# A change to a kernel

A Trainium2 kernel in raw Bass. Each change is traced through the code before it is run; then its result is given, and at the end why.

## The inputs

From the reference program:

~~~python
kernel_name = 'mk_audio_tower_d1_tok_audfeat512_r4_6028d5'
~~~

The reference program's inputs, by name, type and shape:

~~~text
x: float32 [8, 375, 128]
L0_tok_W: float32 [128, 640]
L0_tok_b: float32 [128]
L0_tok_gamma: float32 [128]
L0_tok_beta: float32 [128]
L0_attn_in_proj_w: float32 [512, 128]
L0_attn_x_proj_w: float32 [33, 256]
L0_attn_dt_w: float32 [256, 1]
L0_attn_dt_b: float32 [256]
L0_attn_conv_w: float32 [256, 1, 3]
L0_attn_conv_b: float32 [256]
L0_attn_A_log: float32 [256, 16]
L0_attn_D_param: float32 [256]
L0_attn_out_w: float32 [128, 256]
L0_attn_ln_g: float32 [256]
L0_attn_ln_b: float32 [256]
L0_ffn_w1: float32 [64, 128, 256]
L0_ffn_b1: float32 [64, 256]
L0_ffn_w2: float32 [64, 256, 128]
L0_ffn_b2: float32 [64, 128]
L0_ffn_router_w: float32 [128, 64]
L0_ffn_router_b: float32 [64]
~~~

## The kernel

This version passes the check below. Parts that the changes do not touch are left out, as marked.

~~~python
import math
from contextlib import ExitStack
import numpy as np
import concourse.bass as bass
from concourse import mybir
F32 = mybir.dt.float32
F16 = mybir.dt.float16
BF16 = mybir.dt.bfloat16
ALU = mybir.AluOpType
ACT = mybir.ActivationFunctionType
AX = mybir.AxisListType
P = 128
SEQS, FRAMES, DIM = 8, 375, 128
TAPS = 5
T = FRAMES - TAPS + 1
TOKENS = SEQS * T
INNER, HALVES = 256, 2
STATES = 16
EXPERTS, HIDDEN, TOPK = 64, 256, 42
EPS = 1e-5
BIAS = 32
# ... lines 22 to 26 left out
PASSES = 6
WIDE = -(-TOKENS // PASSES)
PAD = PASSES * WIDE - TOKENS
FULL_TILES = WIDE // P
PART = WIDE - FULL_TILES * P
# ... lines 32 to 35 left out
GROUP = 8
GROUPS = EXPERTS // GROUP
# ... lines 38 to 40 left out
EARLY = 2
TOWER_IN = 16 * 13
FIRST_IN = 16 * 5
XSCALE, WSCALE = 16.0, 16.0
CSCALE = 1024.0
# ... lines 46 to 53 left out
def done(turn):
    return turn + 1 + BIAS
def build(nc, x, tok_w, tok_b, gamma, beta, in_w, xproj_w, dt_w, dt_b, conv_w, conv_b, a_log, d_par,
          out_w, ln_g, ln_b, w1, b1, w2, b2, router_w, router_b, out):
    with ExitStack() as kept:
        def keep(name, shape, dt=F32):
            return kept.enter_context(nc.sbuf_tensor(name, shape, dt))
        hT = keep("hT", [P, TOKENS + PAD])
        ident = keep("ident", [P, P])
# ... lines 63 to 65 left out
        comb = keep("comb", [P, TOKENS + PAD], F16)
# ... lines 67 to 138 left out
def clear(nc, sems):
    nums = sorted(s.num for s in sems)
    first = nums[0]
    for at, num in enumerate(nums):
        if at + 1 == len(nums) or nums[at + 1] != num + 1:
            nc.gpsimd.sem_clear(range(first, num + 1))
            first = nums[min(at + 1, len(nums) - 1)]
    nc.all_engine_barrier()
def whole(nc, hT, ident, ones_ln, x_hi, x_lo, comb, consts, early, setup, dt_row, tower_in,
          loaded, first_in, w1, w2, out, begin):
    sems = []
    with ExitStack() as ctx:
# ... lines 151 to 155 left out
        def bank(name, shape=(P, 512)):
# ... lines 157 to 160 left out
        vec, rb, out_gT, out_bias, rw_neg, ones_row, ones_inner, eps, root_at, ln_scale, b2_hi, b2_lo, sel = (
# ... lines 162 to 203 left out
        yb, cen2, sq2 = (sb(n, [P, HALVES, T]) for n in ("yb", "cen2", "sq2"))
        yz, yn = yb, cen2
        rs2, cen3, sq3, rs3, xn3, lnv, step_2, r0_2, r0sq_2 = (
# ... lines 207 to 209 left out
        top, ssum, srec, wsum, wrec = (sb(n, [P, 3]) for n in ("top", "ssum", "srec", "wsum", "wrec"))
# ... lines 211 to 221 left out
        BUFS = 4
        W_GROUP = 4 * GROUP_COLS
        w_all = late("w_all", [P, GROUPS * W_GROUP], F16)
        m = [late(f"m{i}", [P, HALVES, WIDE]) for i in range(BUFS)]
        m_hi = [late(f"m_hi{i}", [P, HALVES, WIDE], F16) for i in range(BUFS)]
        m_lo = [late(f"m_lo{i}", [P, HALVES, WIDE], F16) for i in range(BUFS)]
        o_T = late("o_T", [P, WIDE])
        o_rows = late("o_rows", [P, FULL_TILES + 1, P])
        pair = [bank(f"pair{i}", (P, 2 * 512)) for i in range(2)]
        ysum = [bank(f"ysum{i}") for i in range(HALVES)]
# ... lines 232 to 240 stand in the diff
        z_bank, xp_bank, out_bank = post[:, HALVES * P:2 * HALVES * P], ysum[0], ysum[1]
        first_mean = [conv[0], conv[2]]
        first_x = [[conv[1], conv[3]], [ysum[0], ysum[1]]]
        first_z = [[conv[0], post], [post, pre]]
# ... lines 245 to 247 left out
        def sem(name):
            sems.append(ctx.enter_context(nc.semaphore(name)))
            return sems[-1]
        x_in = [sem(f"x_in{i}") for i in range(4)]
        w_in, vecs_in = sem("w_in"), sem("vecs_in")
        ident_ready, ones_ready = sem("ident_ready"), sem("ones_ready")
        flipped, flip_copied = sem("flipped"), sem("flip_copied")
        conv_ready, conv_out, stats_ready = sem("conv_ready"), sem("conv_out"), sem("stats_ready")
        bn_vector, bn_scalar = sem("bn_vector"), sem("bn_scalar")
        MOMENTS, VEPS, BN_PRODUCT, BN_STEP, BN_RSTD, BN_GAIN = range(1, 7)
        BN_LN, BN_R0, BN_R0SQ = range(1, 4)
        scaled, normed = sem("scaled"), sem("normed")
        xp_zeroed, pick_made, pick_ready = (sem(n) for n in ("xp_zeroed", "pick_made", "pick_ready"))
        tap_rows_ready, rw_ready = sem("tap_rows_ready"), sem("rw_ready")
        eps_ready, waited = sem("eps_ready"), sem("waited")
        zero_ready, a_capped_ready, a_exp_ready, a_neg_ready = (
            sem(n) for n in ("zero_ready", "a_capped_ready", "a_exp_ready", "a_neg_ready"))
        in_flipped, xp_flipped, out_flipped = sem("in_flipped"), sem("xp_flipped"), sem("out_flipped")
        in_copied, xp_copied, out_copied = sem("in_copied"), sem("xp_copied"), sem("out_copied")
        bias_summed, bias_ready = sem("bias_summed"), sem("bias_ready")
        pe_events = {n: sem(n) for n in (
# ... lines 269 to 271 left out
        act_events = {n: sem(n) for n in (
# ... lines 273 to 276 left out
        dve_events = {n: sem(n) for n in (
# ... lines 278 to 286 left out
        ev = {**pe_events, **act_events, **dve_events, **pool_events, **sp_events}
        def tokens(buf, b, at=0, n=T, parts=slice(0, P)):
# ... lines 289 to 297 left out
        def rsqrt_scalar(act, i, b, var):
# ... lines 299 to 302 left out
            if i == 3:
                act.activation(r0[i][:], lnv[:], ACT.Exp, scale=-0.5, bias=ln_scale[:]).then_inc(ev[f"r0_steps{i}"], 1)
            else:
                act.activation(r0[i][:], lnv[:], ACT.Exp, scale=-0.5).then_inc(ev[f"r0_steps{i}"], 1)
# ... lines 307 to 309 left out
        def rsqrt_vector(dve, i, b, var):
            dve.wait_ge(ev[f"r0_squared{i}"], done(b))
            dve.wait_ge(ev[f"rs{i}_ready"], done(b - 1))
            dve.scalar_tensor_tensor(out=step[i][:], in0=var, scalar=EPS, in1=r0sq[i][:],
                                     op0=ALU.add, op1=ALU.mult).then_inc(ev[f"vr_ready{i}"], 1)
        def newton_step(act, i, b):
            act.wait_ge(ev[f"vr_ready{i}"], done(b))
            act.activation(step[i][:], step[i][:], ACT.Identity, scale=-0.5, bias=root_at[:]).then_inc(ev[f"step_ready{i}"], 1)
        def make_root(eng, i, b, free, at):
            eng.wait_ge(ev[f"step_ready{i}"], done(b))
            eng.wait_ge(ev[free], at)
            eng.tensor_tensor(rs[i][:], step[i][:], r0[i][:], ALU.mult).then_inc(ev[f"rs{i}_ready"], 1)
        WHEN = {
# ... lines 323 to 326 left out
            "z_in1": 29, "raw3": 31, "silu": 31, "sum_up": 5, "gate": 4, "mean2": 6, "center2": 8, "sq2": 9,
            "var2": 8, "rsqrt2_scalar": 10, "rsqrt2_vector": 12, "newton2": 12, "root2": 11, "norm2": 12, "out_proj": 14, "residual": 17,
            "mean3": 15, "center3": 19, "sq3": 17, "var3": 19, "rsqrt3_scalar": 20, "rsqrt3_vector": 23, "newton3": 23, "root3": 24,
            "norm3": 24, "logits": 26, "x_high": 28, "x_low": 30, "top": 29, "exp": 26, "probs": 30, "exp_again": 29,
            "drop1": 31, "drop2": 32, "drop3": 33, "weights": 34, "cw_high": 33, "cw_low": 32, "comb_flip": 33, "comb_out": 34,
# ... lines 332 to 345 stand in the diff
            bank = in_bank(b)
            if hit(at, "mean1"):
                pe.wait_ge(normed, b + 1)
                if b == 2:
# ... lines 350 to 352 left out
                pe.matmul(bank[:, 0:T], ones_ln[:], tokens(hT, b), start=True, stop=True).then_inc(ev["mean1"], 1)
            if hit(at, "var1"):
                pe.wait_ge(ev["sq1_ready"], done(b))
                pe.matmul(bank[:, 0:T], ones_ln[:], sq1[:], start=True, stop=True).then_inc(ev["var1"], 1)
# ... lines 357 to 365 left out
            for h in range(HALVES):
                if hit(at, f"z_in{h}"):
                    pe.wait_ge(ev["raw_ready"], done(4 * b + 1 + h))
                    pe.matmul(bank[:, 0:T], z_T[:, h, :], xn1[:, 1:T + 1], start=True, stop=True).then_inc(ev["z_ready"], 1)
# ... lines 370 to 388 left out
        def in_scalar(act, b, at):
            bank = in_bank(b)
# ... lines 391 to 455 left out
        def in_vector(dve, b, at):
            bank = in_bank(b)
# ... lines 458 to 504 left out
            eng.tensor_tensor(yz[:], yb[:], zg[b % 3][:], ALU.mult).then_inc(ev["gated"], 1)
# ... lines 506 to 532 left out
        def sum_states(pe, b, s):
# ... lines 534 to 541 left out
            last.then_inc(ev["summed"], 1)
            if s == NS - 1:
                pe.wait_ge(ev["summed"], done(n))
# ... lines 545 to 556 left out
        def decays(act, b, s):
# ... lines 558 to 561 left out
            for h in range(HALVES):
                last = act.activation(dA[s % DEEP][:, h, 1:T], delta[q][:, h, 1:T], ACT.Exp, scale=a_neg[:, h, s:s + 1])
            last.then_inc(ev["dA_ready"], 1)
        def early_scalar(act, b, at):
            if hit(at, "early_high") and b < EARLY * SPLITS:
                if b == 0:
                    act.wait_ge(out_copied, 2)
                    act.wait_ge(bias_ready, 1)
# ... lines 570 to 577 stand in the diff
                grp, layer, i = b // SPLITS, b % SPLITS // 2, b % 2
                pool.wait_ge(early_scaled, b + 1)
                pool.tensor_tensor(split_part(1, grp, layer, i), staged(layer, i), split_part(0, grp, layer, i), ALU.subtract
                                   ).then_inc(early_lo, 1)
        def scan_scalar(act, b, s, beside):
            if s + AHEAD < NS:
                decays(act, b, s + AHEAD)
            elif b + 1 < SEQS:
# ... lines 586 to 593 left out
        def scan_vector(dve, b, s, beside):
# ... lines 595 to 600 left out
            dve.tensor_tensor(by_half, dx[q][:], by_half, ALU.mult).then_inc(ev["bx_ready"], 1)
# ... lines 602 to 610 left out
        def scan_gpsimd(pool, b, s, beside):
# ... lines 612 to 614 left out
            pool.wait_ge(ev[f"c_in{s % DEEP}"], 16 * (NS // DEEP * b + s // DEEP + 1) + BIAS)
            pool.wait_ge(ev["summed"], done(n - HC_DEEP))
# ... lines 617 to 619 left out
        def post_tensor(pe, b, at, when=WHEN):
            if hit(at, "mean2", when):
                pe.wait_ge(ev["gated"], done(b))
                if b == 0:
                    pe.wait_ge(ev["raw_ready"], done(4 * 2 + 3))
                pe.wait_ge(ev["comb_ready"], done(b - 1))
                for h in range(HALVES):
                    last = pe.matmul(post[:, 0:T], ones_inner[:], yz[:, h, :], start=(h == 0), stop=(h == 1))
                last.then_inc(ev["mean2"], 1)
            if hit(at, "var2", when):
                pe.wait_ge(ev["sq2_ready"], done(b))
                for h in range(HALVES):
                    last = pe.matmul(post[:, 0:T], ones_inner[:], sq2[:, h, :], start=(h == 0), stop=(h == 1))
                last.then_inc(ev["var2"], 1)
            if hit(at, "out_proj", when):
                pe.wait_ge(ev["yn_ready"], done(b))
                for h in range(HALVES):
                    last = pe.matmul(post[:, 0:T], out_gT[:, h, :], yn[:, h, :], start=(h == 0), stop=(h == 1))
                last.then_inc(ev["proj_ready"], 1)
            if hit(at, "mean3", when):
                pe.wait_ge(ev["h_ready"], done(b))
                pe.matmul(post[:, 0:T], ones_ln[:], tokens(hT, b), start=True, stop=True).then_inc(ev["mean3"], 1)
            if hit(at, "var3", when):
                pe.wait_ge(ev["sq3_ready"], done(b))
                pe.matmul(post[:, 0:T], ones_ln[:], sq3[:], start=True, stop=True).then_inc(ev["var3"], 1)
            if hit(at, "logits", when):
                pe.wait_ge(ev["xn3_ready"], done(b))
                for i, at in enumerate(ROUTE_AT):
                    pe.matmul(post[:, i * EXPERTS:(i + 1) * EXPERTS], xn3[:, at:at + P], rw_neg[:], start=True, stop=False)
                    last = pe.matmul(post[:, i * EXPERTS:(i + 1) * EXPERTS], ones_row[:], rb[:], start=False, stop=True)
                last.then_inc(ev["logits_ready"], 1)
            if hit(at, "comb_flip", when):
                pe.wait_ge(ev["cw_ready"], done(b))
                for i, at in enumerate(ROUTE_AT):
                    last = pe.transpose(post[:, at:at + P], cw[:, i, :, :].rearrange("p a e -> p (a e)"), ident[:])
                last.then_inc(ev["comb_flipped"], 1)
        def post_scalar(act, b, at, when=WHEN):
# ... lines 657 to 703 left out
        def post_vector(dve, b, at, when=WHEN):
# ... lines 705 to 752 left out
            if hit(at, "weights", when):
# ... lines 754 to 762 left out
                dve.scalar_tensor_tensor(out=cw[:, :, 0, :], in0=wm[:], scalar=CSCALE, in1=over_experts(wrec[:]),
                                         op0=ALU.mult, op1=ALU.mult).then_inc(ev["cw_big_ready"], 1)
        def post_gpsimd(pool, b, at, when=WHEN):
            if hit(at, "gate", when):
                make_gate(pool, b)
            if hit(at, "root2", when):
                make_root(pool, 2, b, "yn_ready", done(b - 1))
            if hit(at, "norm2", when):
                make_norm2(pool, b)
            if hit(at, "root3", when):
                make_root(pool, 3, b, "xn3_ready", done(b - 1))
            if hit(at, "norm3", when):
                make_norm3(pool, b)
            if hit(at, "x_low", when):
                pool.wait_ge(ev["xhi_ready"], done(b))
                pool.tensor_tensor(tokens(x_lo, b), xn3[:], tokens(x_hi, b), ALU.subtract).then_inc(ev["xlo_ready"], 1)
            if hit(at, "cw_low", when):
                pool.wait_ge(ev["cw_hi_ready"], done(b))
                pool.tensor_tensor(cw[:, :, 1, :], cw[:, :, 0, :], cw_hi[:], ALU.subtract).then_inc(ev["cw_ready"], 1)
        def steps(eng, in_stage, dt_stage, scan_stage, post_stage, b, early_stage=None):
            for s in range(NS):
                def beside(half):
# ... lines 785 to 797 left out
                    if b + 2 < SEQS:
                        in_stage(eng, b + 2, at)
                    if early_stage:
                        early_stage(eng, b, at)
                scan_stage(eng, b, s, beside)
# ... lines 803 to 810 stand in the diff
                eng.sem_inc(ev[name], BIAS + UNUSED.get(name, 0))
        def first_center(dve, b, cen):
            dve.wait_ge(ev["mean1"], done(b))
            dve.tensor_tensor(cen, tokens(hT, b), first_mean[b][:, 0:T], ALU.subtract).then_inc(ev["cen1_ready"], 1)
        def first_rsqrt_scalar(act, b, r0, r0sq):
# ... lines 816 to 818 left out
            act.activation(r0[:], lnv[:], ACT.Exp, scale=-0.5).then_inc(ev["r0_steps1"], 1)
            act.wait_ge(ev["r0_steps1"], done(2 * b + 1))
            act.activation(r0sq[:], r0[:], ACT.Square).then_inc(ev["r0_squared1"], 1)
        def first_norm(dve, b, cen, r0, r0sq, step, rs, xn):
            dve.wait_ge(ev["r0_squared1"], done(b))
            dve.scalar_tensor_tensor(out=step[:], in0=first_mean[b][:, 0:T], scalar=EPS, in1=r0sq[:],
                                     op0=ALU.add, op1=ALU.mult).then_inc(ev["vr_ready1"], 1)
            dve.wait_ge(ev["vr_ready1"], done(b))
            dve.scalar_tensor_tensor(out=rs[:], in0=step[:], scalar=-3.0, in1=r0[:],
                                     op0=ALU.add, op1=ALU.mult).then_inc(ev["rs1_ready"], 1)
            dve.wait_ge(ev["rs1_ready"], done(b))
            dve.scalar_tensor_tensor(out=xn[:, 1:T + 1], in0=cen, scalar=-0.5, in1=rs[:],
                                     op0=ALU.mult, op1=ALU.mult).then_inc(ev["xn1_ready"], 1)
# ... lines 832 to 841 left out
            last.then_inc(ev["xc_ready"], 1)
        def first_silu_z(act, b):
            for h in range(HALVES):
                act.wait_ge(ev["z_ready"], done(2 * b + h))
# ... lines 846 to 852 stand in the diff
        b2_hi_ready, b2_ready = sem("b2_hi_ready"), sem("b2_ready")
        up_ready = [sem(f"up{h}_ready") for h in range(HALVES)]
        cast_ready, gelu_done, m_ready = sem("cast_ready"), sem("gelu_done"), sem("m_ready")
        hi_ready, down_done = sem("hi_ready"), sem("down_done")
        lo_ready = {"dve": sem("dve_lo_ready"), "pool": sem("pool_lo_ready")}
        o_ready, o_flipped, rows_ready, stored = (
# ... lines 859 to 864 stand in the diff
        LAYERS = 2
        SPLITS = 2 * LAYERS
        def weight(part, layer, grp, j, h):
            return w_all[:, bass.ds(W_GROUP * grp + (2 * part + layer) * GROUP_COLS + (HALVES * j + h) * P, P)]
        def span(buf, b):
            return buf[:, bass.ds(b * WIDE, WIDE)]
        def wait_lo(eng, group, j):
            who = LO_ON[j % GROUP]
            per = LO_ON.count(who)
            eng.wait_ge(lo_ready[who], done(per * group + LO_ON[:j].count(who)))
        def wait_split(pe, grp, count):
            if grp < EARLY:
# ... lines 877 to 944 stand in the diff
                act.wait_ge(up_ready[h], done(n))
                act.activation(m[j % BUFS][:, h, :], up_bank[j % 2][h][:, 0:WIDE], ACT.Gelu, scale=1 / (XSCALE * WSCALE),
                               bias=b1_T[:, bass.ds(BLOCKS * grp + HALVES * j + h, 1)]).then_inc(gelu_done, 1)
        def high(act, n, j):
# ... lines 949 to 966 stand in the diff
                high(act, n, GROUP - 1)
        def staged(layer, i):
            return stage[i][:].rearrange("p (c k) -> p k c", k=BLOCKS) if layer == 0 else stage[i][:]
        def split_part(part, grp, layer, i):
            at = W_GROUP * grp + (2 * part + layer) * GROUP_COLS
# ... lines 972 to 1054 stand in the diff
        X_GROUPS, W_GROUPS = -(-ROW_TILES // 4), -(-TAPS // 4)
        LOAD_TILES = [(0, 4), (4, 12), (12, ROW_TILES - 1)]
        block = ctx.enter_context(nc.Block())
        @block.sync
        def _(sp):
            start(sp, sp_events)
            sp.dma_start(wrow[:], tok_w).then_inc(w_in, 16)
            for i, (a, z) in enumerate(LOAD_TILES):
# ... lines 1063 to 1067 left out
            for dst, src, into in later_loads:
                sp.dma_start(dst, src).then_inc(into, 16)
            def load(g, layer, i):
# ... lines 1071 to 1073 left out
                else:
                    sp.wait_ge(split_lo, at - 1 - EARLY * SPLITS)
                sp.dma_start(*weight_load(stage, w1, w2, g, layer, i)).then_inc(stage_in[i], 16)
            for b in range(SEQS):
# ... lines 1078 to 1080 left out
                sp.wait_ge(ev["c_stored"], 16 * (b + 1) + BIAS)
                for s in range(NS):
                    n = NS * b + s
                    sp.wait_ge(ev["hc_ready"], done(n - DEEP))
                    sp.dma_start(cs[s % DEEP][:], c_rows[q][s:s + 1, :].broadcast_to([P, T])).then_inc(ev[f"c_in{s % DEEP}"], 16)
# ... lines 1086 to 1088 left out
            sp.sem_inc(stored, BIAS)
# ... lines 1090 to 1092 left out
            def store(b, last_rows):
                sp.wait_ge(rows_ready, done(b))
                sp.dma_start(out_tokens[bass.ds(b * WIDE, FULL_TILES * P), :].rearrange("(n p) d -> p n d", p=P),
                             o_rows[:, 0:FULL_TILES, :]).then_inc(stored, 16)
# ... lines 1097 to 1103 left out
        def _(pool):
            start(pool, pool_events)
            pool.memset(ident[:], 0.0).then_inc(ident_ready, 1)
# ... lines 1107 to 1134 left out
            for i in range(2):
                pool.wait_ge(sel_made, i + 1)
                pool.affine_select(out=sel_raw[:], in_=sel_raw[:], compare_op=ALU.not_equal, fill=SELSCALE,
                                   base=-(EXPERTS - 1) - EXPERTS * i, pattern=[[1, EXPERTS]], channel_multiplier=1
                                   ).then_inc(sel_made, 1)
            pool.wait_ge(sel_made, 3)
            UNITS = P // GROUP
            for a, z in ((0, GROUP), (GROUP, EXPERTS)):
                pool.tensor_copy(sel[:, a * UNITS:z * UNITS].rearrange("p (e r) -> p e r", r=UNITS),
                                 sel_raw[:, a:z].unsqueeze(2).broadcast_to([P, z - a, UNITS])).then_inc(sel_ready, 1)
            for buf in (x_hi, x_lo, comb, hT):
# ... lines 1146 to 1152 stand in the diff
            start(pe, pe_events)
            for sm in (*up_ready, cast_ready, down_done, o_flipped):
                pe.sem_inc(sm, BIAS)
            pe.wait_ge(ident_ready, 2)
            pe.wait_ge(w_in, 16)
            for g in range(W_GROUPS):
                for k in range(4 * g, min(4 * g + 4, TAPS)):
                    last = pe.transpose(flip[g % 2][:, k % 4, :], wrow[:, k * DIM:(k + 1) * DIM], ident[:])
# ... lines 1161 to 1199 left out
            for b in range(2):
                pe.wait_ge(normed, b + 1)
                pe.matmul(first_mean[b][:, 0:T], ones_ln[:], tokens(hT, b), start=True, stop=True).then_inc(ev["mean1"], 1)
# ... lines 1203 to 1232 left out
                cast_states(pe, 0, st)
            run(pe, in_tensor, dt_tensor, scan_tensor, post_tensor)
            pe.wait_ge(sel_ready, 2)
            pe.wait_ge(b2_ready, 1)
            pe.wait_ge(padded, 4)
# ... lines 1238 to 1251 stand in the diff
        def _(act):
            start(act, act_events)
            for sm in (gelu_done, hi_ready, rows_ready):
                act.sem_inc(sm, BIAS)
            act.preload_act_table_set("natural_log_exp_and_others")
            for g in range(W_GROUPS):
                n = min(4, TAPS - 4 * g)
                act.wait_ge(flipped, g + 1)
                act.copy(wT[:, 4 * g:4 * g + n, :], flip[g % 2][:, 0:n, :]).then_inc(flip_copied, 1)
# ... lines 1261 to 1276 left out
            act.activation(bn_r0[:], bn_log[:], ACT.Exp, scale=-0.5).then_inc(bn_scalar, 1)
# ... lines 1278 to 1288 left out
            act.copy(z_T[:], z_bank.rearrange("p (n e) -> p n e", e=P)).then_inc(in_copied, 1)
# ... lines 1290 to 1297 left out
            act.wait_ge(first_in, FIRST_IN)
            act.copy(b2_hi[:], b2_in[:]).then_inc(b2_hi_ready, 1)
# ... lines 1300 to 1307 left out
            dt_scalar(act, 0, "dt_exp")
            dt_scalar(act, 0, "dt_rec")
            dt_scalar(act, 0, "dt_squares")
            act.wait_ge(a_neg_ready, 1)
# ... lines 1312 to 1327 stand in the diff
            for sm in (m_ready, lo_ready["dve"], o_ready):
                dve.sem_inc(sm, BIAS)
            dve.memset(xp_T[:], 0.0).then_inc(xp_zeroed, 1)
            for b in range(SEQS):
                if b == 5:
                    dve.wait_ge(tower_in, TOWER_IN)
                    for i in range(3):
                        for h in range(HALVES):
                            last = dve.tensor_scalar(tap_rows[:, i, h, :], in_rows[:, h, :], taps[:, h, i:i + 1], None, ALU.mult)
                    last.then_inc(tap_rows_ready, 1)
                    dve.tensor_scalar(a_capped[:], a_raw[:], A_LOG_CAP, None, ALU.min).then_inc(a_capped_ready, 1)
                    dve.tensor_scalar(rw_neg[:], rw[:], -1 / XSCALE, None, ALU.mult).then_inc(rw_ready, 1)
                dve.wait_ge(conv_out, b + 1)
                dve.bn_stats(stats[:, b, :], hT[:, b * T:(b + 1) * T]).then_inc(stats_ready, 1)
            dve.wait_ge(stats_ready, SEQS)
            dve.bn_aggr(mv[:], stats[:].rearrange("p b s -> p (b s)")).then_inc(bn_vector, 1)
            dve.wait_ge(bn_vector, MOMENTS)
            dve.tensor_scalar(veps[:], mv[:, 1:2], EPS, None, ALU.add).then_inc(bn_vector, 1)
            dve.wait_ge(bn_scalar, BN_R0SQ)
            dve.wait_ge(bn_vector, VEPS)
            dve.tensor_tensor(bn_step[:], bn_r0sq[:], veps[:], ALU.mult).then_inc(bn_vector, 1)
            dve.wait_ge(bn_vector, BN_PRODUCT)
            dve.tensor_scalar(bn_step[:], bn_step[:], -0.5, 1.5, ALU.mult, ALU.add).then_inc(bn_vector, 1)
            dve.wait_ge(bn_vector, BN_STEP)
            dve.tensor_tensor(rstd[:], bn_step[:], bn_r0[:], ALU.mult).then_inc(bn_vector, 1)
            dve.wait_ge(bn_vector, BN_RSTD)
            dve.wait_ge(vecs_in, 48)
            dve.tensor_tensor(gain[:], rstd[:], vecs[:, 1:2], ALU.mult).then_inc(bn_vector, 1)
            dve.wait_ge(bn_vector, BN_GAIN)
            def scale_bn(b):
                at = hT[:, b * T:(b + 1) * T]
                dve.tensor_scalar(at, at, mv[:, 0:1], gain[:, 0:1], ALU.subtract, ALU.mult).then_inc(scaled, 1)
# ... lines 1360 to 1382 left out
            dve.tensor_scalar(a_neg[:], a_exp[:], -1.0, None, ALU.mult).then_inc(a_neg_ready, 1)
# ... lines 1384 to 1387 left out
            dve.tensor_tensor(b2_lo[:], b2_in[:], b2_hi[:], ALU.subtract).then_inc(b2_ready, 1)
            dt_vector(dve, 0, "b_c_rest")
            dt_vector(dve, 0, "b_c_low")
            make_dt_s(dve, 0)
            make_series(dve, 0, 0)
# ... lines 1393 to 1407 stand in the diff
        "L0_ffn_router_w", "L0_ffn_router_b"]
_COLUMNS = ["L0_tok_b", "L0_tok_gamma", "L0_tok_beta", "L0_attn_dt_b", "L0_attn_conv_b", "L0_attn_D_param",
            "L0_attn_ln_g", "L0_attn_ln_b"]
def kernel(**inputs):
# ... lines 1412 to 1430 left out
~~~

## The check

Each version is built for the chip and then run in the instruction-level simulator with its race detector on. The run must end, and the outputs must be finite and agree with the reference within bounds. A version can fail by a data race, a semaphore race, a deadlock, NaN or inf, wrong values, a read of memory that it has not written, or a refusal by the build. The simulator fills memory that was never written with NaN and refuses most reads of bytes that still belong to an earlier tile. The race detector takes semaphore waits and drains, with what follows from them, as order. Queue order serves between TensorE's matmuls and transposes, except in the row-tile case below; on another engine it does not order a compute instruction's write after an earlier compute instruction's read, whatever the distance. It also counts as data races, when nothing orders them, two engines on one PSUM bank and 32-partition quadrant, reads included; two matmuls from different row tiles of one tiling mode into one bank and quadrant; and two Pool instructions in which different Q7 cores both read or both write the same 16 partitions, the cores being counted from each operand's start partition. A wait on an engine's compute instruction covers its earlier compute instructions. Most reads of SBUF or PSUM bytes last written under another tensor's name are refused, padding included.

## Change 1, to the kernel above

~~~diff
--- before.py
+++ after.py
@@ -232,9 +232,10 @@
         pre = bank("pre")
         post = bank("post")
         up_bank = [[pair[j][:, h * 512:(h + 1) * 512] for h in range(HALVES)] for j in range(2)]
-        cast = [pre, ysum[0]]
+        cast = [post, pre]
         y = ysum[1]
-        turned = post
+        turned = ysum[0]
+        opening_y = [ysum[1], ysum[0]]
         flip = [ysum[i][:].rearrange("p (a b) -> p a b", b=P) for i in range(2)]
         conv = [pair[i // 2][:, i % 2 * 512:(i % 2 + 1) * 512] for i in range(4)]
         tap_banks = [pre[:, 0:HALVES * P], pre[:, HALVES * P:2 * HALVES * P], post[:, 0:HALVES * P]]
@@ -332,14 +333,15 @@
             "early_high": 12, "early_low": 14,
         }
         TAIL = {
-            "sum_up": 0, "gate": 0, "mean2": 0, "center2": 2, "sq2": 3, "var2": 3, "rsqrt2_scalar": 5, "rsqrt2_vector": 5,
-            "newton2": 5, "root2": 5, "norm2": 5, "out_proj": 6, "residual": 7, "mean3": 7, "center3": 9, "sq3": 9,
-            "var3": 8, "rsqrt3_scalar": 10, "rsqrt3_vector": 10, "newton3": 12, "root3": 11, "norm3": 11, "logits": 12, "x_high": 14,
-            "x_low": 15, "top": 13, "exp": 14, "probs": 14, "exp_again": 15, "drop1": 15, "drop2": 16, "drop3": 16,
-            "weights": 16, "cw_high": 17, "cw_low": 15, "comb_flip": 15, "comb_out": 21,
+            "sum_up": 0, "gate": 0, "mean2": 3, "center2": 5, "sq2": 6, "var2": 6, "rsqrt2_scalar": 8, "rsqrt2_vector": 8,
+            "newton2": 8, "root2": 8, "norm2": 8, "out_proj": 9, "residual": 10, "mean3": 10, "center3": 12, "sq3": 12,
+            "var3": 11, "rsqrt3_scalar": 13, "rsqrt3_vector": 13, "newton3": 15, "root3": 14, "norm3": 14, "logits": 15, "x_high": 17,
+            "x_low": 18, "top": 16, "exp": 17, "probs": 17, "exp_again": 18, "drop1": 18, "drop2": 19, "drop3": 19,
+            "weights": 19, "cw_high": 20, "cw_low": 18, "comb_flip": 19, "comb_out": 24,
         }
+        LEFT = {"cw_high": 1, "comb_flip": 1, "comb_out": 3}
         def hit(at, name, when=WHEN):
-            return at == (name if isinstance(at, str) else when[name])
+            return at == (name if isinstance(at, str) else when.get(name))
         def in_bank(b):
             return post if b == 2 else pre
         def in_tensor(pe, b, at):
@@ -570,8 +572,8 @@
                     act.wait_ge(pick_ready, 1)
                     act.wait_ge(sel_ready, 2)
                     act.wait_ge(rw_ready, 1)
-                split_high(act, b // SPLITS, b % SPLITS // 2, b % 2)
-                act.wait_ge(split_hi[0], b + 1)
+                early_high(act, b // SPLITS, b % SPLITS // 2, b % 2)
+                act.wait_ge(early_hi, b + 1)
                 act.activation(stage[b % 2][:], stage[b % 2][:], ACT.Copy, scale=WSCALE).then_inc(early_scaled, 1)
         def early_gpsimd(pool, b, at):
             if hit(at, "early_low") and b < EARLY * SPLITS:
@@ -803,8 +805,12 @@
         def run(eng, in_stage, dt_stage, scan_stage, post_stage, early_stage=None):
             for b in range(SEQS):
                 steps(eng, in_stage, dt_stage, scan_stage, post_stage, b, early_stage)
+        def finish_routing(eng, post_stage):
             for at in range(2 * NS, 3 * NS):
                 post_stage(eng, SEQS - 2, at)
+        def chains(eng, post_stage, item):
+            post_stage(eng, SEQS - 2, item, LEFT)
+            post_stage(eng, SEQS - 1, item, TAIL)
         UNUSED = {"raw_ready": 2 * 2 * HALVES, "step_ready1": 2}
         def start(eng, events):
             for name in events:
@@ -846,7 +852,7 @@
                 last = act.activation(zg[b][:, h, :], first_z[b][h][:, 0:T], ACT.Silu)
             last.then_inc(ev["zg_ready"], 1)
         stage_in = [sem(f"stage{i}_in") for i in range(2)]
-        split_hi, split_lo = [sem(f"split{i}_hi") for i in range(2)], sem("split_lo")
+        early_hi, split_hi, split_lo = sem("early_hi"), sem("split_hi"), sem("split_lo")
         padded = sem("padded")
         early_scaled, early_lo = sem("early_scaled"), sem("early_lo")
         sel_made, sel_ready = sem("sel_made"), sem("sel_ready")
@@ -859,6 +865,8 @@
             sem("o_ready"), sem("o_flipped"), sem("rows_ready"), sem("stored"))
         UP_AHEAD = 3
         POST_GROUP = 5
+        OPENING = [(0, 0), (1, 0), (0, 1), (1, 1), *((grp, p) for grp in range(2, GROUPS) for p in range(2))]
+        ONE_CAST = 6
         LAST = NS * SEQS - 1
         LO_ON = ["dve", "pool", "pool", "pool"] * 2
         STORES = 2
@@ -877,68 +885,95 @@
                 pe.wait_ge(early_lo, SPLITS * grp + count)
             else:
                 pe.wait_ge(split_lo, SPLITS * (grp - EARLY) + count)
-        def spread(pe, b, grp, u):
-            n = EXPERTS * b + GROUP * grp
-            pe.wait_ge(m_ready, done(n - GROUP - 1))
-            pe.matmul(cast[u][:, 0:WIDE], sel[:, bass.ds(P * grp, P)], span(comb, b), start=True, stop=True).then_inc(cast_ready, 1)
-        def up(pe, b, grp, j):
-            n = EXPERTS * b + GROUP * grp + j
+        def cast_bank(k):
+            return pre if k < ONE_CAST else cast[k % 2]
+        def spread(pe, b, grp, k, bank):
+            if isinstance(k, int) and k < ONE_CAST:
+                pe.wait_ge(m_ready, done(GROUP * k - 1))
+            elif isinstance(k, int) and k == ONE_CAST:
+                pe.wait_ge(ev["comb_ready"], done(SEQS - 1))
+            else:
+                pe.wait_ge(m_ready, done(GROUP * k - GROUP - 1))
+            pe.matmul(bank[:, 0:WIDE], sel[:, bass.ds(P * grp, P)], span(comb, b), start=True, stop=True).then_inc(cast_ready, 1)
+        def up(pe, b, grp, j, n):
             for h in range(HALVES):
                 pe.wait_ge(gelu_done, done(2 * (n - 2) + h))
                 w_h, w_l = (weight(part, 0, grp, j, h) for part in range(2))
                 pe.matmul(up_bank[j % 2][h][:, 0:WIDE], w_h, span(x_hi, b), start=True, stop=False)
                 pe.matmul(up_bank[j % 2][h][:, 0:WIDE], w_h, span(x_lo, b), start=False, stop=False)
                 pe.matmul(up_bank[j % 2][h][:, 0:WIDE], w_l, span(x_hi, b), start=False, stop=True).then_inc(up_ready[h], 1)
-        def down(pe, b, grp, j, last):
-            n = EXPERTS * b + GROUP * grp + j
-            pe.wait_ge(hi_ready, done(n))
-            wait_lo(pe, GROUPS * b + grp, j)
+        def down(pe, k, grp, j, last, into):
+            pe.wait_ge(hi_ready, done(GROUP * k + j))
+            wait_lo(pe, k, j)
             for h in range(HALVES):
                 w_h, w_l = (weight(part, 1, grp, j, h) for part in range(2))
-                pe.matmul(y[:, 0:WIDE], w_h, m_hi[j % BUFS][:, h, :], start=False, stop=False)
-                pe.matmul(y[:, 0:WIDE], w_h, m_lo[j % BUFS][:, h, :], start=False, stop=False)
-                mm = pe.matmul(y[:, 0:WIDE], w_l, m_hi[j % BUFS][:, h, :], start=False, stop=last and h == HALVES - 1)
+                pe.matmul(into[:, 0:WIDE], w_h, m_hi[j % BUFS][:, h, :], start=False, stop=False)
+                pe.matmul(into[:, 0:WIDE], w_h, m_lo[j % BUFS][:, h, :], start=False, stop=False)
+                mm = pe.matmul(into[:, 0:WIDE], w_l, m_hi[j % BUFS][:, h, :], start=False, stop=last and h == HALVES - 1)
             mm.then_inc(down_done, 1)
-        def tensor_start(pe, b):
-            pe.wait_ge(o_ready, done(b - 1))
-            pe.matmul(y[:, 0:WIDE], b2_hi[:], span(comb, b), start=True, stop=False)
-            pe.matmul(y[:, 0:WIDE], b2_lo[:], span(comb, b), start=False, stop=False)
-        def turn_back(pe, b):
+        def tensor_start(pe, b, into):
+            pe.matmul(into[:, 0:WIDE], b2_hi[:], span(comb, b), start=True, stop=False)
+            pe.matmul(into[:, 0:WIDE], b2_lo[:], span(comb, b), start=False, stop=False)
+        def turn_back(pe, b, into=turned):
             pe.wait_ge(o_ready, done(b))
             pe.wait_ge(rows_ready, done(b - 1))
             for i, (a, z) in enumerate(OUT_TILES):
-                last = pe.transpose(turned[0:z, i * P:(i + 1) * P], o_T[:, a:a + z], ident[:])
+                last = pe.transpose(into[0:z, i * P:(i + 1) * P], o_T[:, a:a + z], ident[:])
             last.then_inc(o_flipped, 1)
-        def tensor_group(pe, b, grp, u, first, tail, end, between=None):
+        def tensor_opening(pe):
+            for k, (grp, p) in enumerate(OPENING):
+                for j in range(GROUP):
+                    to_k, to_j = (k, j + UP_AHEAD) if j + UP_AHEAD < GROUP else (k + 1, j + UP_AHEAD - GROUP)
+                    to_grp, to_p = OPENING[to_k] if to_k < len(OPENING) else (0, 2)
+                    if to_j == 0:
+                        if to_p == 0:
+                            wait_split(pe, to_grp, 2)
+                        if to_k == 2:
+                            pe.wait_ge(ev["xlo_ready"], done(SEQS - 2))
+                        if to_k == len(OPENING):
+                            pe.wait_ge(ev["xlo_ready"], done(SEQS - 1))
+                        if to_k >= ONE_CAST:
+                            spread(pe, to_p, to_grp, to_k, cast_bank(to_k))
+                    up(pe, to_p, to_grp, to_j, GROUP * to_k + to_j)
+                    if to_j == 1 and 0 < to_k < ONE_CAST:
+                        spread(pe, to_p, to_grp, to_k, cast_bank(to_k))
+                    if j == 0 and grp == 0:
+                        tensor_start(pe, p, opening_y[p])
+                    if p == 0 and j % (GROUP // 2) == 0:
+                        wait_split(pe, grp, 3 + j // (GROUP // 2))
+                    down(pe, k, grp, j, grp == GROUPS - 1 and j == GROUP - 1, opening_y[p])
+                    chains(pe, post_tensor, GROUP * k + j)
+                    if k == len(OPENING) - 1 and j == 2:
+                        turn_back(pe, 0, opening_y[0])
+        def tensor_group(pe, b, grp, u, tail, end, between=None):
+            k = GROUPS * b + grp
             for j in range(GROUP):
                 ahead = j + UP_AHEAD
                 if not (tail and end and ahead >= GROUP):
                     to_b, to_grp, to_j = b, grp, ahead
                     if ahead >= GROUP:
                         to_b, to_grp, to_j = (b + 1, 0, ahead - GROUP) if tail else (b, grp + 1, ahead - GROUP)
-                    if first and not (tail and ahead >= GROUP) and to_j == 0:
-                        wait_split(pe, to_grp, 2)
-                    if first and tail and to_j == 0:
-                        pe.wait_ge(ev["xlo_ready"], done(SEQS - 1))
-                        pe.wait_ge(ev["comb_ready"], done(SEQS - 1))
+                    to_k = GROUPS * to_b + to_grp
                     if to_j == 0:
-                        spread(pe, to_b, to_grp, 1 - u)
-                    up(pe, to_b, to_grp, to_j)
+                        if isinstance(k, int) and k == GROUPS * 2:
+                            pe.wait_ge(o_ready, done(1))
+                        spread(pe, to_b, to_grp, to_k, cast[1 - u])
+                    up(pe, to_b, to_grp, to_j, GROUP * to_k + to_j)
                 if j == 0 and isinstance(grp, int) and grp == 0:
-                    tensor_start(pe, b)
-                if first and j % (GROUP // 2) == 0:
-                    wait_split(pe, grp, 3 + j // (GROUP // 2))
-                down(pe, b, grp, j, tail and j == GROUP - 1)
-                if first:
-                    post_tensor(pe, SEQS - 1, GROUP * grp + j, TAIL)
+                    if isinstance(b, int) and b == 2:
+                        pe.wait_ge(rows_ready, done(0))
+                    else:
+                        pe.wait_ge(o_ready, done(b - 1))
+                    tensor_start(pe, b, y)
+                down(pe, k, grp, j, tail and j == GROUP - 1, y)
                 if between and u == 0 and j == 2:
                     between()
-        def gelu(act, b, grp, j):
-            n = EXPERTS * b + GROUP * grp + j
+        def gelu(act, k, grp, j):
+            n = GROUP * k + j
             if j >= BUFS:
-                wait_lo(act, GROUPS * b + grp, j - BUFS)
+                wait_lo(act, k, j - BUFS)
             else:
-                wait_lo(act, GROUPS * b + grp - 1, j - BUFS + GROUP)
+                wait_lo(act, k - 1, j - BUFS + GROUP)
             if isinstance(n, int) and n == 0:
                 act.wait_ge(ev["scan_done"], done(LAST))
             for h in range(HALVES):
@@ -949,18 +984,30 @@
             act.wait_ge(m_ready, done(n))
             act.wait_ge(down_done, done(n - BUFS))
             act.copy(m_hi[j % BUFS][:], m[j % BUFS][:]).then_inc(hi_ready, 1)
-        def scalar_group(act, b, grp, u, first, tail, end, between=None):
+        def copy_rows(act, b, source=turned):
+            act.wait_ge(o_flipped, done(b))
+            act.wait_ge(stored, 16 * STORES * b + BIAS)
+            act.copy(o_rows[:, 0:FULL_TILES, :], source[:, 0:FULL_TILES * P].rearrange("p (n d) -> p n d", d=P))
+            act.copy(o_rows[0:PART, FULL_TILES, :], source[0:PART, FULL_TILES * P:(FULL_TILES + 1) * P]
+                     ).then_inc(rows_ready, 1)
+        def scalar_opening(act):
+            for k, (grp, p) in enumerate(OPENING):
+                for j in range(GROUP):
+                    n = GROUP * k + j
+                    gelu(act, k, grp, j)
+                    if n > 0:
+                        if n == 1:
+                            act.wait_ge(ev["summed"], done(LAST))
+                        high(act, n - 1, (j - 1) % GROUP)
+                    chains(act, post_scalar, n)
+                    if k == len(OPENING) - 1 and j == 4:
+                        copy_rows(act, 0, opening_y[0])
+        def scalar_group(act, b, grp, u, tail, end, between=None):
+            k = GROUPS * b + grp
             for j in range(GROUP):
-                n = EXPERTS * b + GROUP * grp + j
-                gelu(act, b, grp, j)
-                if first and not tail and j in (2, 4) and grp + 1 >= EARLY:
-                    split_high(act, grp + 1, 0, j // 2 - 1)
-                if not (first and isinstance(grp, int) and grp == 0 and j == 0):
-                    if first and n == 1:
-                        act.wait_ge(ev["summed"], done(LAST))
-                    high(act, n - 1, (j - 1) % GROUP)
-                if first:
-                    post_scalar(act, SEQS - 1, GROUP * grp + j, TAIL)
+                n = GROUP * k + j
+                gelu(act, k, grp, j)
+                high(act, n - 1, (j - 1) % GROUP)
                 if between and u == 1 and j == 1:
                     between()
             if end and tail:
@@ -972,83 +1019,94 @@
             if layer == 0:
                 return w_all[:, at:at + GROUP_COLS].rearrange("p (k c) -> p k c", k=BLOCKS)[:, :, i * P // 2:(i + 1) * P // 2]
             return w_all[:, at + i * STAGE_COLS:at + (i + 1) * STAGE_COLS]
-        def split_high(eng, grp, layer, i):
+        def early_high(act, grp, layer, i):
             if grp == 0 and layer == 0:
-                eng.wait_ge(first_in, FIRST_IN)
+                act.wait_ge(first_in, FIRST_IN)
             else:
-                eng.wait_ge(stage_in[i], 16 * (LAYERS * grp + layer))
-            if grp >= EARLY:
-                eng.wait_ge(ev["summed"], done(LAST))
-                eng.wait_ge(ev["gated"], done(SEQS - 1))
+                act.wait_ge(stage_in[i], 16 * (LAYERS * grp + layer))
+            act.activation(split_part(0, grp, layer, i), staged(layer, i), ACT.Copy, scale=WSCALE).then_inc(early_hi, 1)
+        def parts_of(k):
+            if k < 4:
+                return [(EARLY, k // 2, k % 2)]
+            return [(k // 2 + 1, k % 2, i) for i in range(2)] if k // 2 + 1 < GROUPS else []
+        def split_high(dve, grp, layer, i):
+            dve.wait_ge(stage_in[i], 16 * (LAYERS * grp + layer))
+            dve.wait_ge(ev["summed"], done(LAST))
+            dve.wait_ge(ev["gated"], done(SEQS - 1))
             if grp >= POST_GROUP:
-                eng.wait_ge(ev["comb_ready"], done(SEQS - 1))
-            if grp < EARLY or layer == 0:
-                eng.activation(split_part(0, grp, layer, i), staged(layer, i), ACT.Copy, scale=WSCALE
-                               ).then_inc(split_hi[0], 1)
-            else:
-                eng.tensor_scalar(split_part(0, grp, 1, i), staged(1, i), WSCALE, None, ALU.mult
-                                  ).then_inc(split_hi[1], 1)
+                dve.wait_ge(ev["comb_ready"], done(SEQS - 1))
+            dve.tensor_scalar(split_part(0, grp, layer, i), staged(layer, i), WSCALE, None, ALU.mult).then_inc(split_hi, 1)
         def split_low(dve, grp, layer, i):
-            at = 2 * (grp - EARLY) + i + 1
-            dve.wait_ge(split_hi[layer], at + (EARLY * SPLITS if layer == 0 else 0))
+            dve.wait_ge(split_hi, SPLITS * (grp - EARLY) + LAYERS * layer + i + 1)
             dve.scalar_tensor_tensor(out=split_part(1, grp, layer, i), in0=staged(layer, i), scalar=WSCALE,
                                      in1=split_part(0, grp, layer, i), op0=ALU.mult, op1=ALU.subtract
                                      ).then_inc(split_lo, 1)
-        def weigh(dve, b, grp, u, j):
-            n = EXPERTS * b + GROUP * grp + j
+        def weigh(dve, k, j, bank):
+            n = GROUP * k + j
             dve.wait_ge(gelu_done, done(2 * n + 1))
             if isinstance(n, int) and n < BUFS:
                 dve.wait_ge(ev["summed"], done(LAST))
             if j == 0:
-                dve.wait_ge(cast_ready, done(GROUPS * b + grp))
+                dve.wait_ge(cast_ready, done(k))
             dve.tensor_tensor(m[j % BUFS][:], m[j % BUFS][:],
-                              cast[u][:, 0:WIDE].unsqueeze(1).broadcast_to([P, HALVES, WIDE]), ALU.mult).then_inc(m_ready, 1)
+                              bank[:, 0:WIDE].unsqueeze(1).broadcast_to([P, HALVES, WIDE]), ALU.mult).then_inc(m_ready, 1)
         def low(eng, n, j):
             eng.wait_ge(hi_ready, done(n))
             eng.wait_ge(down_done, done(n - BUFS))
             eng.tensor_tensor(m_lo[j % BUFS][:], m[j % BUFS][:], m_hi[j % BUFS][:], ALU.subtract).then_inc(lo_ready[LO_ON[j]], 1)
-        def vector_group(dve, b, grp, u, first, tail, end, between=None):
+        def add_up(dve, b, item, source=y):
+            dve.wait_ge(down_done, done(item))
+            dve.wait_ge(o_flipped, done(b - 1))
+            dve.scalar_tensor_tensor(out=o_T[:], in0=source[:, 0:WIDE], scalar=1 / CSCALE, in1=span(hT, b),
+                                     op0=ALU.mult, op1=ALU.add).then_inc(o_ready, 1)
+        def vector_opening(dve):
+            for k, (grp, p) in enumerate(OPENING):
+                parts = parts_of(k)
+                for j in range(GROUP):
+                    n = GROUP * k + j
+                    weigh(dve, k, j, cast_bank(k))
+                    if n > 0 and LO_ON[(j - 1) % GROUP] == "dve":
+                        low(dve, n - 1, (j - 1) % GROUP)
+                    for part, at in zip(parts, (2, 5)):
+                        if j == at:
+                            split_high(dve, *part)
+                        if j == at + 1:
+                            split_low(dve, *part)
+                    chains(dve, post_vector, n)
+                    if k == len(OPENING) - 1 and j == 1:
+                        add_up(dve, 0, GROUP * k - 1, opening_y[0])
+        def vector_group(dve, b, grp, u, tail, end, between=None):
+            k = GROUPS * b + grp
             for j in range(GROUP):
-                n = EXPERTS * b + GROUP * grp + j
-                weigh(dve, b, grp, u, j)
-                if LO_ON[(j - 1) % GROUP] == "dve" and not (first and isinstance(grp, int) and grp == 0 and j == 0):
+                n = GROUP * k + j
+                weigh(dve, k, j, cast[u])
+                if LO_ON[(j - 1) % GROUP] == "dve":
                     low(dve, n - 1, (j - 1) % GROUP)
-                if first and grp >= EARLY and j == 0:
-                    split_low(dve, grp, 1, 1)
-                if first and not tail and grp + 1 >= EARLY:
-                    if j in (2, 4):
-                        split_low(dve, grp + 1, 0, j // 2 - 1)
-                    if j in (5, 7):
-                        split_high(dve, grp + 1, 1, j // 2 - 2)
-                    if j == 6:
-                        split_low(dve, grp + 1, 1, 0)
-                if first:
-                    post_vector(dve, SEQS - 1, GROUP * grp + j, TAIL)
                 if between and u == 0 and j == 1:
                     between()
             if end and tail and LO_ON[GROUP - 1] == "dve":
                 low(dve, n, GROUP - 1)
-        def gpsimd_group(pool, b, grp, u, first, tail, end, between=None):
+        def gpsimd_opening(pool):
+            for k in range(len(OPENING)):
+                for j in range(GROUP):
+                    if LO_ON[j] == "pool":
+                        low(pool, GROUP * k + j, j)
+                    chains(pool, post_gpsimd, GROUP * k + j)
+        def gpsimd_group(pool, b, grp, u, tail, end, between=None):
             for j in range(GROUP):
                 if LO_ON[j] == "pool":
                     low(pool, EXPERTS * b + GROUP * grp + j, j)
-                if first:
-                    post_gpsimd(pool, SEQS - 1, GROUP * grp + j, TAIL)
-        def sequence(eng, group, b, first=False, end=False, between=None):
-            if first:
-                for grp in range(GROUPS):
-                    group(eng, b, grp, grp % 2, first, grp == GROUPS - 1, end, between)
-                return
+        def sequence(eng, group, b, end=False, between=None):
             for u in range(2):
-                group(eng, b, u, u, first, False, end, between)
+                group(eng, b, u, u, False, end, between)
             with eng.Fori(1, GROUPS // 2 - 1) as two_groups:
                 for u in range(2):
-                    group(eng, b, 2 * two_groups + u, u, first, False, end)
+                    group(eng, b, 2 * two_groups + u, u, False, end)
             for u in range(2):
-                group(eng, b, GROUPS - 2 + u, u, first, u == 1, end)
+                group(eng, b, GROUPS - 2 + u, u, u == 1, end)
         def passes(eng, group, between=None):
-            sequence(eng, group, 0, first=True)
-            with eng.Fori(1, PASSES - 1) as b:
+            sequence(eng, group, 2, between=between and (lambda: between(1)))
+            with eng.Fori(3, PASSES - 1) as b:
                 sequence(eng, group, b, between=between and (lambda: between(b - 1)))
             sequence(eng, group, PASSES - 1, end=True, between=between and (lambda: between(PASSES - 2)))
         x_rows = x.rearrange("b t d -> (b t) d")
@@ -1146,7 +1204,9 @@
                 pool.memset(buf[:, TOKENS:TOKENS + PAD], 0.0).then_inc(padded, 1)
             pool.sem_inc(lo_ready["pool"], BIAS)
             run(pool, in_gpsimd, dt_gpsimd, scan_gpsimd, post_gpsimd, early_gpsimd)
+            finish_routing(pool, post_gpsimd)
             pool.wait_ge(ev["summed"], done(LAST))
+            gpsimd_opening(pool)
             passes(pool, gpsimd_group)
         @block.tensor
         def _(pe):
@@ -1238,14 +1298,15 @@
             pe.wait_ge(ev["xlo_ready"], done((WIDE - 1) // T))
             pe.wait_ge(ev["comb_ready"], done((WIDE - 1) // T))
             pe.wait_ge(ev["dtabs_ready"], done(2 * SEQS - 1))
-            spread(pe, 0, 0, 0)
+            spread(pe, 0, 0, 0, cast_bank(0))
             wait_split(pe, 0, 2)
             for j in range(2):
                 pe.wait_ge(ev["scan_done"], done(LAST - 1 + j))
-                up(pe, 0, 0, j)
+                up(pe, 0, 0, j, j)
                 sum_states(pe, SEQS - 1, NS - LAG + j)
-            up(pe, 0, 0, 2)
+            up(pe, 0, 0, 2, 2)
             pe.wait_ge(ev["y_ready2"], done(SEQS - 1))
+            tensor_opening(pe)
             passes(pe, tensor_group, lambda b: turn_back(pe, b))
             turn_back(pe, PASSES - 1)
         @block.scalar
@@ -1312,16 +1373,11 @@
             act.wait_ge(zero_ready, 4 + DEEP)
             for st in range(AHEAD):
                 decays(act, 0, st)
-            def copy_rows(b):
-                act.wait_ge(o_flipped, done(b))
-                act.wait_ge(stored, 16 * STORES * b + BIAS)
-                act.copy(o_rows[:, 0:FULL_TILES, :], turned[:, 0:FULL_TILES * P].rearrange("p (n d) -> p n d", d=P))
-                act.copy(o_rows[0:PART, FULL_TILES, :], turned[0:PART, FULL_TILES * P:(FULL_TILES + 1) * P]
-                         ).then_inc(rows_ready, 1)
             run(act, in_scalar, dt_scalar, scan_scalar, post_scalar, early_scalar)
             act.preload_act_table_set("gelu_and_others")
-            passes(act, scalar_group, copy_rows)
-            copy_rows(PASSES - 1)
+            scalar_opening(act)
+            passes(act, scalar_group, lambda b: copy_rows(act, b))
+            copy_rows(act, PASSES - 1)
         @block.vector
         def _(dve):
             start(dve, dve_events)
@@ -1393,15 +1449,12 @@
             make_series(dve, 0, 1)
             make_delta(dve, 0)
             make_dx(dve, 0)
-            def add_up(b):
-                dve.wait_ge(down_done, done(EXPERTS * b + EXPERTS - 1))
-                dve.wait_ge(o_flipped, done(b - 1))
-                dve.scalar_tensor_tensor(out=o_T[:], in0=y[:, 0:WIDE], scalar=1 / CSCALE, in1=span(hT, b),
-                                         op0=ALU.mult, op1=ALU.add).then_inc(o_ready, 1)
             run(dve, in_vector, dt_vector, scan_vector, post_vector)
+            finish_routing(dve, post_vector)
             dve.wait_ge(padded, 4)
-            passes(dve, vector_group, add_up)
-            add_up(PASSES - 1)
+            vector_opening(dve)
+            passes(dve, vector_group, lambda b: add_up(dve, b, EXPERTS * b + EXPERTS - 1))
+            add_up(dve, PASSES - 1, EXPERTS * PASSES - 1)
 _INS = ["x", "L0_tok_W", "L0_tok_b", "L0_tok_gamma", "L0_tok_beta", "L0_attn_in_proj_w", "L0_attn_x_proj_w",
         "L0_attn_dt_w", "L0_attn_dt_b", "L0_attn_conv_w", "L0_attn_conv_b", "L0_attn_A_log", "L0_attn_D_param",
         "L0_attn_out_w", "L0_attn_ln_g", "L0_attn_ln_b", "L0_ffn_w1", "L0_ffn_b1", "L0_ffn_w2", "L0_ffn_b2",
~~~

### Trace

1. The diff, in order:
   - Bank names: `cast = [post, pre]`, `turned = ysum[0]`, `y = ysum[1]` kept, new `opening_y = [ysum[1], ysum[0]]`.
   - `TAIL` shifted; new `LEFT`; `hit` uses `when.get`.
   - `early_high` and `early_hi`; `finish_routing` leaves `run`; new `chains`.
   - Semaphores `early_hi`, `split_hi`, `split_lo`; `OPENING` (16 groups), `ONE_CAST = 6`.
   - PE: `spread`, `up`, `down`, `tensor_start`, `turn_back`, `tensor_opening`, `tensor_group`.
   - ACT: `gelu`, `copy_rows`, `scalar_opening`, `scalar_group`.
   - DVE: all late splits, `weigh`, `add_up`, `vector_opening`, `vector_group`. Pool: `gpsimd_opening`.
   - `passes` starts at pass 2; engine blocks call the openings.

2. Numbers. T = 371, TOKENS = 2968, WIDE = 495, GROUPS = 8. `OPENING` runs (0,0),(1,0),(0,1),(1,1),(2,0),(2,1)...(7,0),(7,1), so k = 0..15 and items 0..127. Pass 0 spans tokens 0..494 and pass 1 spans 495..989, batches 1 and 2.

3. Cast banks. Does a spread overwrite a cast still being read? For k = 1..5 everything is in `pre`, and `spread` waits `m_ready` done(8k-1), the last weigh of group k-1. k = 6 goes to `post` after `comb_ready` done(7), which follows the tail's use of `post`. k = 7 goes to `pre` after item 47, the last reader of group 5. k = 8 goes to `post` after item 55. k = 16 goes to `cast[0]`, and `vector_group` with u = 0 reads `cast[0]`. Readers and writers agree.

4. Does the early spread deadlock? For to_k = 1 it is issued at PE item 6, needing weigh of item 7. up(7) was issued at item 4, and up(9) just before already needs gelu(7). DVE and ACT must first finish chain item 6, but PE's var2 at 6 is used by rsqrt2 at 8, so nothing in item 6 needs PE's item 6. At item 14 PE has no chain entry, and logits is at 15. No cycle appears here in the printed tables.

5. Leftover routing. PE and ACT no longer run indices 32..47 for batch 6. `LEFT` gives cw_high 1, comb_flip 1, comb_out 3. Pool blocks in `finish_routing` at cw_low (32) until cw_high at item 1, whose engine is in left-out lines but must be one without `finish_routing` for the scheme to work. ACT item 1 needs gelu(1), then `summed` done(LAST) and high(0), none of which needs a Pool low. PE item 3 waits for comb_out at item 3, which needs up(3), issued at PE item 0. This closes as far as the printed lines go.

6. Weight splits. `parts_of`: k = 0..3 gives group 2's four parts; k = 4 gives (3,0,*), k = 5 gives (3,1,*), k = 12 and 13 give group 7. The `split_low` threshold is 4(grp-2)+2·layer+i+1, which matches DVE issue order. PE needs group 3's first layer at k = 5, j = 5, and it was made in k = 4. The wait `split_lo` >= 4(grp-2)+count fits too. Group 7's first layer is needed at k = 13, j = 5, made during k = 12.

7. Accumulators in the opening. `down(..., opening_y[p])` puts pass 0 into ysum[1] and pass 1 into ysum[0]. Each gets one start=True `tensor_start`, at k = 0 and k = 2. The banks differ, so neither start clears the other's written bits; the Trainium skill's PSUM page limits that clearing to the output's bank and quadrants. The scan's readers are covered by `ev["y_ready2"]` before `tensor_opening`.

8. Finishing pass 0. DVE at k = 15, j = 1 runs `add_up(dve, 0, GROUP * k - 1, opening_y[0])`: it waits for item 119, the last down of k = 14, and reads ysum[1]. PE's `turn_back(pe, 0, opening_y[0])` at j = 2 waits `o_ready` done(0) and writes ysum[1]. ACT copies the same bank at j = 4. All three name one bank and are in order.

9. Finishing pass 1. Which bank is read? `passes` calls `sequence(eng, group, 2, between=... between(1))`, and for DVE that is `lambda b: add_up(dve, b, EXPERTS * b + EXPERTS - 1)`. The call is add_up(dve, 1, 127) with the default `source=y`, which is ysum[1]. Pass 1's sum stands in ysum[0] by step 7. No printed line moves it or passes `opening_y[1]`.

10. Who else is on ysum[1] then? On PE, group k = 16, j = 0: `if isinstance(b, int) and b == 2: pe.wait_ge(rows_ready, done(0))`, then `tensor_start(pe, b, y)` writes ysum[1] with start=True, then `down(pe, 16, 0, 0, ..., y)` writes it again. Neither waits for `o_ready` done(1). The `pe.wait_ge(o_ready, done(1))` inside `to_j == 0` is reached only at j = 5, and `turn_back(1)` is reached at j = 2. The rows wait covers only ACT's copy of pass 0.

11. DVE in the same stretch: vector_group b = 2, u = 0, j = 1 issues weigh(129), low(128), then `add_up(1)`. Its waits are `down_done` done(127) and `o_flipped` done(0), both satisfied without reference to item 128. PE's down(128) waits for hi(128) and lo(128); `LO_ON[0]` is "dve", so it is released by the very low(128) placed just before add_up. PE then runs six matmuls into ysum[1] while DVE reads columns 0..494 of it. Does anything order them? down_done(128) is not waited on by add_up, and PE does not wait on o_ready(1) until later. Even tensor_start has no completion that add_up waits for. The pair is unordered.

12. The skill's PSUM page says a TensorE write and a VectorE read in one bank and quadrant at once are a collision, and its rule is to semaphore-guard PSUM by bank and quadrant. Later passes are safe: b = 3 takes the other branch, `o_ready` done(b - 1), before its tensor_start into y. Only pass 2 was given the weaker wait, suited to pass 1 being read from ysum[0].

13. Weighing. The unordered access between PE's pass-2 writes and DVE's add_up(1) on ysum[1] follows from the waits on every schedule. The same slip would give wrong rows for tokens 495..989, since ysum[0] is never read as a sum. The race is expected to be reported first. The rest of the traced hand-offs close.

Verdict before the run: it fails with a data race (chance of passing: 4 in 100).

### Result

The version failed with a data race.

~~~text
PsumBankConflict: PSUM bank conflict (core 0): DVE READ(ysum1) and the earlier PE WRITE(ysum1) both use PSUM bank 5, partitions 0-31, and nothing orders them: the earlier instruction is PE instruction #2436 and engine DVE is only synchronized with PE instructions through #2422.
Prior Instruction I-5683 :  PE Matmult out=[dt.float32@ysum1_set:[[512, 128], [1, 495]]] in=[dt.float16@m_hi0_set+495:[[990, 128], [1, 495]], dt.float16@w_all_set+6272:[[65536, 128], [1, 128]]] start_tensor_calc=False stop_tensor_calc=False tile_size=(128, 128) tile_position=(0, 0)  update:S[down_done]++1
Current Instruction I-18151 : DVE TensorScalarPtr wait:S[o_flipped]>=33 out=[dt.float32@o_T_set:[[495, 128], [1, 495]]] in=[dt.float32@ysum1_set:[[512, 128], [1, 495]], 0.0009765625, dt.float32@hT_set+495:[[2970, 128], [1, 495]]] op0=AluOpType.mult reverse0=False op1=AluOpType.add reverse1=False apply_transpose=False is_tensor_scalar_addr=False is_scalar_tensor_tensor=True is_tensor_tensor_scan=False negate_second_output=False  update:S[o_ready]++1
~~~

## Trying a fix

Steps 9 to 11 found it: `hT_set+495` and `o_flipped` >= 33 identify `add_up` of pass 1; PE #2436 is item 128's last matmul, 14 beyond #2422, item 127's. The default `source=y` is the fault; pass 1 needs `opening_y[1]`, which also corrects its values.

~~~diff
--- before.py
+++ after.py
@@ -1454,5 +1454,6 @@
             dve.wait_ge(padded, 4)
             vector_opening(dve)
-            passes(dve, vector_group, lambda b: add_up(dve, b, EXPERTS * b + EXPERTS - 1))
+            passes(dve, vector_group, lambda b: add_up(dve, b, EXPERTS * b + EXPERTS - 1,
+                                                       opening_y[1] if isinstance(b, int) and b == 1 else y))
             add_up(dve, PASSES - 1, EXPERTS * PASSES - 1)
 _INS = ["x", "L0_tok_W", "L0_tok_b", "L0_tok_gamma", "L0_tok_beta", "L0_attn_in_proj_w", "L0_attn_x_proj_w",
~~~

`add_up` of pass 1 then reads ysum[0], complete at item 127, while pass 2 fills ysum[1]. `turn_back(1)` overwrites ysum[0] only after `o_ready` done(1), and ACT's copy follows `o_flipped`. A loop register is not an int and the last call has b = 4, so both keep `y`. No count or space changes. A fault in the later passes or in the values could still show, but their printed waits close. Chance of passing: 90 in 100.

The patched version passed the check.

The pass confirms that `add_up` of pass 1 belongs on `opening_y[1]`: race and wrong rows are both gone in the simulator; the patched version was not run on a chip. The patch cures the fault and gives up nothing: no wait is added, and pass 2 still fills `ysum[1]` during the read. A stronger wait at `b == 2` in `tensor_group` would order the accesses, yet leave the wrong bank read.

## Why change 1 failed

Two engines' accesses to one PSUM bank and quadrant need an order; the message and the Trainium skill's PSUM page both give the rule, and the page adds that overlapping accesses raise an error and corrupt reads. Before the change every pass used `y`, and `tensor_start` always waited for `o_ready` done(b - 1). On a chip the read could collide with the matmuls (not run), and pass 1 would read the wrong bank whatever the timing.

The trace in hindsight. The forecast was right, and steps 9 to 11 decided it; they hold, and step 11's pair is the one in the message. Step 5 rested on left-out lines and a guess, "must be one without `finish_routing`". Step 7's cover by `y_ready2` also rests on left-out lines. The pass of the patched version settles both for the simulator, along with the deadlock doubts of step 4.

To carry over. When a change moves a result to another bank or buffer for some passes, follow that result to every reader, default arguments included, and check that any wait weakened for the new place still covers the place really read.
